# A change to a kernel

A Trainium2 kernel in Tile. Each change is traced through the code before it is run; then its result is given, and at the end why.

## The inputs

The reference program's inputs, by name, type and shape:

~~~text
x: float32 [4, 32, 128, 128]
L0_conv_key_w: float32 [1, 16, 16, 9, 2]
L0_conv_key_skip_w: float32 [1, 16]
L0_conv_key_skip_b: float32 [16]
L0_conv_query_w: float32 [1, 16, 16, 9, 2]
L0_conv_query_skip_w: float32 [1, 16]
L0_conv_query_skip_b: float32 [16]
L0_conv_value_w: float32 [1, 16, 16, 9, 2]
L0_conv_value_skip_w: float32 [1, 16]
L0_conv_value_skip_b: float32 [16]
L0_conv_proj_w: float32 [16, 1, 32, 17, 2]
L0_conv_proj_skip_w: float32 [16, 1]
L0_conv_proj_skip_b: float32 [1]
L0_conv_norm1_g: float32 [1]
L0_conv_norm1_b: float32 [1]
L0_conv_attn_norm_g: float32 [1]
L0_conv_attn_norm_b: float32 [1]
L0_conv_norm2_g: float32 [1]
L0_conv_norm2_b: float32 [1]
L0_conv_mixer_w1: float32 [1, 1, 32, 17, 2]
L0_conv_mixer_skip_w1: float32 [1, 1]
L0_conv_mixer_skip_b1: float32 [1]
L0_conv_mixer_norm_g1: float32 [1]
L0_conv_mixer_norm_b1: float32 [1]
L0_conv_mixer_w2: float32 [1, 1, 32, 17, 2]
L0_conv_mixer_skip_w2: float32 [1, 1]
L0_conv_mixer_skip_b2: float32 [1]
L0_conv_mixer_norm_g2: float32 [1]
L0_conv_mixer_norm_b2: float32 [1]
L0_conv_mixer_out_g: float32 [1]
L0_conv_mixer_out_b: float32 [1]
L0_ffn_W: float32 [128, 128]
L0_ffn_V: float32 [128, 128]
L0_ffn_gamma: float32 [128]
L0_ffn_beta: float32 [128]
L1_conv_bias: float32 [1, 32, 1, 1]
L1_conv_up_filter: float32 [1, 1, 12, 12]
L1_conv_dn_filter: float32 [1, 1, 12, 12]
L1_ffn_W: float32 [128, 128]
L1_ffn_V: float32 [128, 128]
L1_ffn_gamma: float32 [128]
L1_ffn_beta: float32 [128]
~~~

## The kernel

This version passes the check below. Parts that the changes do not touch are left out, as marked.

~~~python
from contextlib import ExitStack, contextmanager
import numpy as np
import concourse.bass as bass
import concourse.tile as tile
from concourse import mybir
from concourse._compat import with_exitstack
from concourse.masks import make_identity
F32 = mybir.dt.float32
AF = mybir.ActivationFunctionType
ALU = mybir.AluOpType
AX = mybir.AxisListType
PSUM = bass.MemoryType.PSUM
P = 128
NB, NT = 4, 32
NH = 16
KH, KW = 32, 17
# ... lines 17 to 153 left out
HEAD_VECTORS = [
    "query_skip_w", "key_skip_w", "value_skip_w", "proj_skip_w",
    "query_skip_b", "key_skip_b", "value_skip_b",
]
SCALARS = [
    "proj_skip_b", "norm1_g", "norm1_b", "attn_norm_g", "attn_norm_b", "norm2_g", "norm2_b",
# ... lines 160 to 163 left out
N_SC = len(HEAD_VECTORS) * NH + len(SCALARS) + NT
C_E = 0
C_DW = C_E + 130
C_CR = C_DW + 96
C_SW = C_CR + 128
# ... lines 169 to 172 left out
C_DCM = C_SIG + 1
C_ID = C_DCM + 1
C_BO = C_ID + 32
C_TW = C_BO + 128
C_TP = C_TW + KW
C_HP = C_TP + 1
C_DB = C_HP + 1
C_N = C_DB + NB
# ... lines 181 to 183 left out
W_N = 5248
def _constants():
    c = np.zeros((P, C_N), np.float64)
    h = np.arange(128)
    kh = np.arange(-16, 16)
    kw = np.arange(KW)
    eh = np.exp(-2j * np.pi * np.outer(h, kh) / 128) / 128
    ew = np.exp(-2j * np.pi * np.outer(h, kw) / 128) / 128
    h2 = np.arange(64)
    k64 = np.arange(-32, 32)
    k33 = np.arange(33)
    c33 = np.where((k33 == 0) | (k33 == 32), 1.0, 2.0)
    rows = np.exp(2j * np.pi * k64 * (h2[:, None, None] / 64 - h[None, :, None] / 128)).sum(-1) / 128
# ... lines 197 to 204 stand in the diff
    c[:, C_CR : C_CR + 64] = cols.real
    c[:, C_CR + 64 : C_CR + 128] = -cols.imag
    twice = np.where(kw == 0, 1.0, 2.0)[:, None]
    sw = twice * np.exp(2j * np.pi * np.outer(kw, h) / 128)
    sh = np.exp(2j * np.pi * np.outer(kh, h) / 128)
    c[0:32, C_EH2 : C_EH2 + 128] = sh.real
    c[32:64, C_EH2 : C_EH2 + 128] = -sh.imag
    c[64:128, C_EH2 : C_EH2 + 128] = c[0:64, C_EH2 : C_EH2 + 128]
    c[:, C_SIG] = 1.0
    c[:, C_TW : C_TW + KW] = twice[:, 0]
    c[:, C_HP] = 1.0
    c[0::32, C_HP] = 0.5
    for b in range(NB):
        o = 32 * b
        c[o : o + KW, C_SW : C_SW + 128] = sw.real
        c[o : o + KW, C_SW + 128 : C_SW + 256] = sw.imag
# ... lines 221 to 224 left out
        c[o : o + 32, C_DB + b] = 1.0
        c[o, C_DCM] = 1.0
        c[o : o + 32, C_ID : C_ID + 32] = np.eye(32)
        c[o : o + 32, C_BO + o : C_BO + o + 32] = 1.0
        c[o : o + KW, C_TP] = twice[:, 0]
    return np.ascontiguousarray(c.astype(np.float32))
# ... lines 231 to 243 left out
):
    nc = tc.nc
    mm = nc.tensor.matmul
    tt = nc.vector.tensor_tensor
    stt = nc.vector.scalar_tensor_tensor
    ts = nc.vector.tensor_scalar
    keep = ctx.enter_context(tc.tile_pool(name="keep", bufs=1))
    l0 = ctx.enter_context(ExitStack())
    first = l0.enter_context(tc.tile_pool(name="first", bufs=1))
    small = l0.enter_context(tc.tile_pool(name="small0", bufs=3))
    XA = keep.tile([P, NB, NT, P], F32, name="XA")
    WXY = keep.tile([P, 4 * P * TP * NB + 2048], F32, name="WXY")
    WX = WXY[:, : 4 * P * TP * NB].rearrange("p (o h n) -> p o h n", o=4, h=P)
    cst = first.tile([P, C_N], F32, name="cst")
    sc = keep.tile([P, N_SC], F32, name="sc")
    fw = keep.tile([P, 2, 258], F32, name="fw")
    ident = keep.tile([P, P], F32, name="ident")
    make_identity(nc, ident)
    mean_mat = keep.tile([P, P], F32, name="mean_mat")
    nc.vector.memset(mean_mat, 1.0 / P)
# ... lines 264 to 271 left out
    def head(name):
        o = HEAD_VECTORS.index(name) * NH
        return sc[:, o : o + NH]
    def scalar(name):
        o = len(HEAD_VECTORS) * NH + SCALARS.index(name)
        return sc[:, o : o + 1]
    def token_bias(t):
        o = len(HEAD_VECTORS) * NH + len(SCALARS) + t
        return sc[:, o : o + 1]
    def per_head(v):
        return v.unsqueeze(2).broadcast_to([P, NH, NT])
    def per_token(v):
        return v.unsqueeze(1).broadcast_to([P, NH, NT])
    def halves(n, k):
        e = [n * i // k for i in range(k + 1)]
        return [slice(a, b) for a, b in zip(e, e[1:])]
    dcm = cst[:, C_DCM : C_DCM + 1]
# ... lines 289 to 294 left out
    def rsqrt_of(pool, o, v, eps, n):
        e, q, d = (pool.tile([P, NT], F32, tag=f"rq_{k}", name=f"rq_{k}")[:, :n] for k in "eqd")
        nc.vector.tensor_scalar_add(e, v, eps)
        nc.scalar.activation(q, e, AF.Sqrt)
        nc.vector.reciprocal(o, q)
        stt(d, o, -0.5, o, ALU.mult, ALU.mult)
        tt(d, d, e, ALU.mult)
        stt(o, d, 1.5, o, ALU.add, ALU.mult)
# ... lines 303 to 322 left out
    class Inputs:
# ... lines 324 to 333 left out
        def prepare(self):
# ... lines 335 to 337 left out
        def normalised(self, t, r, n, vector=True):
            xn = self.wk.tile([P, NB, P], F32, tag="xn", name="xn")
            for b in range(NB):
                if vector and b % 2 == 0:
                    ts(xn[:, b, :], XA[:, b, t, :], r(b), n(b), ALU.mult, ALU.add)
                else:
                    nc.scalar.activation(xn[:, b, :], XA[:, b, t, :], AF.Identity, bias=n(b), scale=r(b))
            return xn
        def turn(self, xn):
            p = self.ps_t.tile([P, NB, P], F32, tag=self.tags[0], name="ps_xt")
            for b in range(NB):
                nc.tensor.transpose(p[:, b, :], xn[:, b, :], ident)
            return p
        def transposed(self, xn):
            return self.turned(self.turn(xn))
        def turned(self, p):
            xt = self.wk.tile([P, NB, P], F32, tag="xt", name="xt")
            nc.scalar.copy(xt, p)
            return xt
        def multiply(self, t, xt):
            self.held[t] = self.ps_w.tile([P, NB, P], F32, tag=self.tags[1], name="ps_wx")
            mm(self.held[t], self.t[:, 0, :], xt, start=True, stop=True)
        def product_stats(self, t):
            nc.vector.bn_stats(self.stats[:, t, :], self.held[t].rearrange("p b w -> p (b w)"))
        def product_copy(self, t):
            j = t % TP * NB
            nc.scalar.copy(WX[:, t // TP, :, j : j + NB], self.held[t].rearrange("p b w -> p w b"))
# ... lines 365 to 368 left out
    def forward_cols(a1, n, ps):
        p = ps.tile([P, 512], F32, tag="big", name="ps_pf")[:, : 2 * n].rearrange("p (r n) -> p r n", r=2)
        dr, di, ndi = (cst[:, C_DW + 32 * i : C_DW + 32 * i + 32] for i in range(3))
        for out_, w, part, first_ in ((0, dr, 0, True), (0, ndi, 1, False), (1, di, 0, True), (1, dr, 1, False)):
            for b in range(NB):
                mm(p[32 * b : 32 * b + 32, out_, :], w, a1(part, b), start=first_, stop=not first_)
        return p
    def inverse_columns(g, ps, sb):
        p1 = [ps.tile([P, 4, P], F32, tag=f"inv1{k}", name="ps_inv1") for k in range(2)]
        for i in range(4):
            for k in range(2):
                for b in (0, 2, 1, 3):
                    q = slice(32 * b, 32 * b + 32)
                    mm(p1[b // 2][64 * (b % 2) : 64 * (b % 2) + 64, i, :], g(q, i, 1 - k),
                       cst[q, C_SW + 128 * k : C_SW + 128 * k + 128], start=(k == 0), stop=(k == 1))
            if i % 2 == 1:
                yield None
        Q = [sb.tile([P, 4, P], F32, tag=f"invq{k}", name="invq") for k in range(2)]
        for k in range(2):
            nc.scalar.copy(Q[k], p1[k])
            yield Q
    def inverse_rows(Q, b0, ps):
        out_ = []
        for b in (b0, b0 + 1):
            q = slice(64 * (b % 2), 64 * (b % 2) + 64)
            p2 = ps.tile([P, 512], F32, tag="big", name="ps_inv2").rearrange("p (i w) -> p i w", w=P)
            mm(p2, cst[q, C_EH2 : C_EH2 + 128], Q[b0 // 2][q], start=True, stop=True)
# ... lines 396 to 398 left out
    def in_order(*more):
        traced = nc.cur_bb.bb.instructions
        n, last = len(traced), {}
        yield
        E = mybir.EngineType
        for i in traced[n:]:
            if i.engine in (E.PE, E.DVE, E.Activation, E.Pool, *more):
                if i.engine in last:
                    tc.add_manual_dep(
                        i, last[i.engine].name,
                        mybir.DependencyInfo(mybir.DependencyClass.NoSync, mybir.DependencyReason.DATA),
                        reason="in_order")
                last[i.engine] = i
# ... lines 412 to 420 left out
    ones_sq = mw.tile([P, P], F32, name="ones_sq")
    nc.vector.memset(ones_sq, 1.0)
    att = l0.enter_context(ExitStack())
    aw = att.enter_context(tc.tile_pool(name="attw", bufs=1))
    KQ, WQ = 16, 9
    MQ = KQ * WQ
    HB = 16
    Drep = WXY[:, 0:4352].rearrange("p (g k r j w) -> p g k r j w", k=8, r=2, j=4, w=KW)
    Mrep = WXY[:, 4352:5504].rearrange("p (g k r m) -> p g k r m", k=8, r=2, m=MQ // 8)
    m1T = WXY[:, 5504:6592].rearrange("p (a b c) -> p a b c", b=KH, c=KW)
    Frep = WXY[:, 6592:10944].rearrange("p (b k r j w) -> p b k r j w", b=NB, k=8, r=2, j=4)
    CTbd = WXY[:, 10944:11072]
    PTs = WXY[:, 11072:12096].rearrange("p (a b c) -> p a b c", b=4, c=P)
# ... lines 434 to 444 stand in the diff
    tm = WXY[:, 16384 : 16384 + 8 * MQ].rearrange("p (g r m) -> p g r m", g=4, r=2)
    early = ExitStack()
    psa = early.enter_context(tc.tile_pool(name="psa", bufs=2, space=PSUM))
    psb = early.enter_context(tc.tile_pool(name="psb", bufs=3, space=PSUM))
# ... lines 449 to 455 stand in the diff
    Wv = WXY[:H, : 6 * KH * NH].rearrange("p (w r k) -> p w r k", w=3, r=2)
    skips = wp.tile([P, 4], F32, name="skips")
    def load(b, t0):
        nc.sync.dma_start(XA[:, b, t0 : t0 + TC, :], x[b, t0 : t0 + TC].rearrange("t h w -> h t w"))
    load(0, 0)
    load(0, TC)
    nc.scalar.dma_start(W.rearrange("p w r k -> p (w r k)"), spec[:, W_QA:W_VA])
    nc.sync.dma_start(cst[:, :C_SW], consts[:, :C_SW])
    for v in range(4):
        nc.gpsimd.dma_start(skips[:, v : v + 1], scal[v * NH : v * NH + NH].unsqueeze(0).broadcast_to([8, NH]))
    load(0, 2 * TC)
    load(0, 3 * TC)
    taps_in = []
# ... lines 469 to 475 left out
    nc.sync.dma_start(cst[:, C_SW:], consts[:, C_SW:])
# ... lines 477 to 479 left out
    nc.gpsimd.memset(CTbd, 0.0)
    nc.gpsimd.tensor_copy(rep4, cst[:, C_ID : C_ID + 32].unsqueeze(1).broadcast_to([P, 4, 32]))
    dram = early.enter_context(tc.tile_pool(name="replicas", bufs=1, space=bass.MemoryType.DRAM))
    def weights():
        mw_, mp_ = skips[:, 2:3], skips[:, 3:4]
        def hermitian(wr, wi, d, dm):
            tt(d, wr[:, 31:0:-1], wr[:, 1:], ALU.subtract)
# ... lines 487 to 491 left out
        def turned_weights(w, n, name):
            p = big(name).rearrange("p (a w) -> p a w", w=H)
            for r in range(2):
                for j in range(n):
                    nc.tensor.transpose(p[:, n * r + j], w[:, r, P * j : P * j + P], ident[0:H, 0:H])
            return p[:, : 2 * n]
        def mirrors(p, w, n):
            for r in range(2):
                for j in range(n):
                    nc.tensor.transpose(p[:, n * r + j : n * r + j + 1], w[0:1, r, P * j : P * j + P], ident[0:1, 0:1])
        def real_weights(w, m, n):
            tt(w[:, :n, 0], w[:, :n, 0], m[:, :n], ALU.add)
            tt(w[:, n:, 0], w[:, n:, 0], m[:, n:], ALU.subtract)
            ts(w[:, :, 0], w[:, :, 0], 0.5, None, ALU.mult)
            return w[:, :n], w[:, n:]
        def everywhere(t, dst, name):
            n = t.shape[1]
            d = dram.tile([NH, 8, n], F32, name=name)
            nc.sync.dma_start(d.rearrange("h k n -> k h n"), t)
            for h in range(4):
                nc.sync.dma_start(dst[32 * h : 32 * h + 32],
                                  d[h::4].rearrange("g k n -> g (k n)").unsqueeze(0).broadcast_to([32, 4, 8 * n]))
        QK = wp.tile([P, 2, 4, WQ], F32, name="QK")
        m = wp.tile([P, 2, 4], F32, name="mQK")
        pm_ = big("ps_mir")
        for i in range(2):
            p = turned_weights(W[:, 2 * i], 2, "ps_qk")
            mirrors(pm_[:, 4 * i : 4 * i + 4], W[:, 2 * i + 1], 2)
            nc.scalar.copy(QK[:, i], p[:, :, :WQ])
        nc.scalar.copy(m, pm_[:, :8].rearrange("p (i a) -> p i a", i=2))
# ... lines 522 to 525 left out
        stt(t1, qr, sq, kr, ALU.add, ALU.mult)
        tt(t2, qi, ki, ALU.mult)
        tt(t1, t1, t2, ALU.add)
        stt(Mx[:, 0:2], qr, sk, t1, ALU.mult, ALU.add)
        stt(t1, qr, sq, ki, ALU.add, ALU.mult)
        stt(t2, kr, sk, qi, ALU.add, ALU.mult)
        tt(Mx[:, 2:4], t1, t2, ALU.subtract)
# ... lines 533 to 542 left out
        yield True
        hermitian(Wv[:, 2, 0].rearrange("p (k h) -> p k h", h=NH), Wv[:, 2, 1].rearrange("p (k h) -> p k h", h=NH),
# ... lines 545 to 555 left out
        (vr, vi), (pr, pi) = real_weights(VP[:, 0], mv, 4), (VP[:, 1, :4], VP[:, 1, 4:])
# ... lines 557 to 584 left out
    def filters():
# ... lines 586 to 591 left out
        for k in range(2):
# ... lines 593 to 600 left out
            nc.vector.tensor_reduce(rsum, F, AX.X, ALU.add)
            rows = small_([n, n, 2], "frows")
            tt(rows, ident[0:n, 0:n].unsqueeze(2).broadcast_to([n, n, 2]),
               rsum.unsqueeze(1).broadcast_to([n, n, 2]), ALU.mult)
            yield True
            p = big("ps_f")
            mm(p[:n, 0:24], ones_sq[0:n, 0:n], fsq[:, 0:2, :].rearrange("p a b -> p (a b)"), start=True, stop=True)
            mm(p[:n, 24 : 24 + 2 * n], ones_sq[0:n, 0:n], rows.rearrange("p a b -> p (a b)"), start=True, stop=True)
            sums = small_([n, 24 + 2 * n], "sums")
            nc.vector.tensor_copy(sums, p[:n, : 24 + 2 * n])
            yield True
            total = small_([n, 2], "total")
            nc.vector.tensor_reduce(total, sums[:, :24].rearrange("p (a b) -> p a b", a=2), AX.X, ALU.add)
            bound = small_([n, 1], "bound")
            tt(bound, total[:, 0:1], total[:, 0:1], ALU.mult)
            stt(bound, bound, FILTER_TOL * FILTER_TOL, total[:, 1:2], ALU.mult, ALU.mult)
            d = small_([n, 2, 12], "fd")
            tt(d, rsum.unsqueeze(2).broadcast_to([n, 2, 12]), sums[:, :12].unsqueeze(1).broadcast_to([n, 2, 12]),
               ALU.mult)
            stt(d, F, total[:, 0:1], d, ALU.mult, ALU.subtract)
            tt(d, d, d, ALU.mult)
            ts(d, d, bound, None, ALU.is_le)
            nc.vector.tensor_reduce(ok[:n, 2 + k : 3 + k], d.rearrange("p r b -> p (r b)"), AX.X, ALU.add)
            yield True
# ... lines 625 to 627 left out
            nc.vector.reciprocal(total[:, 0:1], total[:, 0:1])
# ... lines 629 to 642 left out
            yield True
        nc.gpsimd.dma_start(hankel[:, P - 1 - PAD : P + PAD], taps)
        yield True
    with (
        tc.tile_pool(name="a1", bufs=2) as a1p,
        tc.tile_pool(name="sco", bufs=1) as sp,
    ):
        rv4 = WXY[:, 17536:18048].rearrange("p (b q t) -> p b q t", b=NB, q=4)
        factors = {}
        def stats(k, n):
            b, t0 = k // 2, HB * (k % 2)
            m = n * HB
            st = a1p.tile([P, NT, 6], F32, name="st")[:, :m]
            for i in range(m):
                nc.vector.bn_stats(st[:, i, :], XA[:, b, t0 + i, :])
                if i % 4 == 3:
                    yield True
            mean, var, r, nmr = (sm([P, NT], f"p1_{k}")[:, :m] for k in "mvrn")
            row_stats(st, m, mean, var)
            rsqrt_of(a1p, r, var, 1e-6, m)
            stt(nmr, mean, -1.0, r, ALU.mult, ALU.mult)
            tt(var, var, r, ALU.mult)
            tt(rv4[:, b, :, t0 : t0 + m], var.unsqueeze(1).broadcast_to([P, 4, m]),
               r.unsqueeze(1).broadcast_to([P, 4, m]), ALU.mult)
            for j in range(n):
                q = slice(HB * j, HB * j + HB)
                factors[k + j] = r[:, q], nmr[:, q]
            yield True
        def normalise(k, images):
            b, t0 = k // 2, HB * (k % 2)
            r, nmr = factors[k]
            for i in images:
                u = XA[:, b, t0 + i, :]
                if i % 8 not in (1, 4, 6):
                    nc.scalar.activation(u, u, AF.Identity, bias=nmr[:, i : i + 1], scale=r[:, i : i + 1])
                else:
                    ts(u, u, r[:, i : i + 1], nmr[:, i : i + 1], ALU.mult, ALU.add)
        def transform(k):
            b, t0 = k // 2, HB * (k % 2)
            if t0 == 0:
                pfs[b] = ps1.tile([P, NT, 16], F32, tag="pf", name="ps_pf")
            A1 = a1p.tile([P, HB, 130], F32, name="A1")
            normalise(k, range(0, 3))
            for n, j in enumerate(range(0, HB, 3)):
                m = min(3, HB - j)
                normalise(k, range(j + 3, min(j + 6, HB)))
# ... lines 689 to 698 stand in the diff
                for g in range(4):
                    half, r = divmod(g, 2)
                    w = (di if r else dr) if part == 0 else (dr if r else ndi)
# ... lines 702 to 713 stand in the diff
            nc.sync.dma_start(normed[n0 : n0 + HB].rearrange("n h w -> h n w"), XA[:, b, t0 : t0 + HB, :])
            yield True
        def scores(b):
            FF = sp.tile([P, 2, 16, NT], F32, tag="KM", name="FF")
            Fe, F4 = FF[:, 0], FF[:, 1]
            nc.scalar.copy(Fe.rearrange("p k t -> p t k"), pfs.pop(b))
            nc.vector.transpose(F4.rearrange("p k w -> p (k w)"), Fe.rearrange("p k t -> p (k t)"))
            yield True
            for g in range(4):
                half, r = divmod(g, 2)
                q = slice(32 * g, 32 * g + 32)
                p = big("ps_fr")[:, : 16 * KW].rearrange("p (k w) -> p k w", w=KW)
                mm(p, rep4[q].rearrange("p h s -> p (h s)"), F4[q, :, :KW], start=True, stop=True)
                nc.scalar.copy(Frep[:, b, :, r, 2 * half : 2 * half + 2].rearrange("p k j w -> p j k w"),
                               p.rearrange("p (j k) w -> p j k w", k=8))
                if g % 2 == 1:
                    yield True
            FK = sp.tile([P, 2, MQ], F32, tag="FK", name="FK")
# ... lines 732 to 734 left out
            KM = sp.tile([P, 4, 2, MQ], F32, tag="KM", name="KM")
            def times(o, x_, r):
                tt(o.rearrange("p g (k m) -> p g k m", k=8), Mrep[:, :, :, x_],
                   FK[:, r].rearrange("p (k m) -> p k m", k=8).unsqueeze(1).broadcast_to([P, 4, 8, MQ // 8]), ALU.mult)
            times(KM[:, :, 0], 0, 0)
            times(KM[:, :, 1], 0, 1)
            yield True
            p = big("ps_fq")
            for k in range(3):
                nc.tensor.transpose(p[:96, 32 * k : 32 * k + 32], fk[0:32, 96 * k : 96 * k + 96], ident[0:32, 0:32])
            FQ = sp.tile([96, 3, 32], F32, tag="FQ", name="FQ")
            nc.scalar.copy(FQ, p[:96, :96].rearrange("p (k t) -> p k t", k=3))
            times(tm[:, :, 0], 1, 1)
            times(tm[:, :, 1], 1, 0)
            yield True
            tt(KM[:, :, 0], KM[:, :, 0], tm[:, :, 0], ALU.subtract)
            tt(KM[:, :, 1], KM[:, :, 1], tm[:, :, 1], ALU.add)
            yield True
            KT = sp.tile([96, 3, 4, P], F32, tag="KT", name="KT")
            keys[0] = KT
            for k in range(3):
                p = big("ps_kt").rearrange("p (g n) -> p g n", g=4)
                for g in range(4):
                    nc.tensor.transpose(p[:96, g], KM[:, g].rearrange("p r m -> p (r m)")[:, 96 * k : 96 * k + 96], ident)
# ... lines 759 to 774 stand in the diff
        for k in range(2):
            for _ in stats(k, 1):
                pass
# ... lines 778 to 862 stand in the diff
    psm = mixing.enter_context(tc.tile_pool(name="psm", bufs=4, space=PSUM))
    squares = late.tile([P, NT], F32, name="squares")
    junk = late.tile([P, 512], F32, name="junk")
    pms = {}
    def mix(k):
        pms[k] = psm.tile([P, 512], F32, tag="pm", name="pm")
        mm(pms[k], CTbd, XR[:, 4 * k : 4 * k + 4, :].rearrange("p h w -> p (h w)"), start=True, stop=True)
    def mix_copy(k):
        nc.scalar.copy(XR[:, 4 * k : 4 * k + 4, :].rearrange("p h w -> p (h w)"), pms[k])
        if (4 * k + 4) % ROWS == 0:
            h = slice(4 * k + 4 - ROWS, 4 * k + 4)
            nc.sync.dma_start(mixed[:, h, :], XR[:, h, :])
    def mix_square(k):
        nc.scalar.activation(junk, pms.pop(k), AF.Square, accum_out=squares[:, k : k + 1])
    FmT = late.tile([P, 2 * KH, KW], F32, name="FmT")
    def mixed_coefficients():
        for q in halves(8, 3):
            n = q.stop - q.start
            p = psm.tile([P, 512], F32, tag="pm", name="ps_cf")[:, : 8 * n * KW].rearrange("p (a w) -> p a w", w=KW)
            for b in range(NB):
                c = slice(32 * b, 32 * b + 32)
                mm(p[c], CTbd[c, c], Frep[c, b, q].rearrange("p k r j w -> p (k r j) w"), start=True, stop=True)
            for r in range(2):
                nc.scalar.copy(FmT.rearrange("p (r j k) w -> p r k j w", r=2, k=8)[:, r, q],
# ... lines 887 to 893 left out
    def norms(np_, psn):
# ... lines 895 to 908 left out
        def weighted(o, total, t):
            nc.vector.tensor_reduce(o, t, AX.X, ALU.add)
            stt(o, total, 2.0, o, ALU.mult, ALU.subtract)
# ... lines 912 to 923 left out
        def FU():
            tt(FuT, Fm, Ym, ALU.add)
            stt(FuT[:, :, 0, 0], YT[:, :, 0, 0], -0.5, FuT[:, :, 0, 0], ALU.mult, ALU.add)
# ... lines 927 to 929 left out
        def D(k):
            tt(GT[:, k], GT[:, k], V2[:, k], (ALU.subtract, ALU.add)[k])
# ... lines 932 to 959 left out
        def WV():
            if redo is not None:
                inputs.prepare()
        def GI():
            ts(gI, ident, scalar("attn_norm_g"), None, ALU.mult)
        def EQ():
            nc.vector.tensor_reduce(total, squares, AX.X, ALU.add)
        def CH():
            stt(var, total, 1.0 / P**2, var, ALU.mult, ALU.add)
            ts(vs[:, 1:2], var, g2e, 1e-10, ALU.mult, ALU.add)
            stt(vs[:, 2:3], vs[:, 1:2], 1e-5, v0, ALU.mult, ALU.add)
# ... lines 971 to 973 left out
        def E1():
            stt(e1, rs[:, 2:3], vs[:, 1:2], rs[:, 1:2], ALU.mult, ALU.mult)
            ts(factors[:, 4:36], cst[:, C_ID : C_ID + 32], e1, scalar("mixer_norm_g1"), ALU.mult, ALU.mult)
        def BC():
            mm(e2[:, 64:96], cst[:, C_BO : C_BO + 128], factors[:, 4:36], start=True, stop=True)
        def H0():
            first_mixer(slice(0, TM), e2[:, 64:96])
            nc.vector.tensor_copy(factors[:, 4:36], e2[:, 64:96])
            stt(factors[:, 0:1], rs[:, 1:2], scalar("norm2_g"), scalar("attn_norm_g"), ALU.mult, ALU.mult)
            nc.vector.tensor_copy(factors[:, 1:2], rs[:, 0:1])
            tt(factors[:, 2:3], vs[:, 0:1], rs[:, 0:1], ALU.mult)
        def N0():
            nc.scalar.mul(H1[:, 0, :, 0:TM], H1[:, 2, :, 0:TM], -1.0)
        work = {"K": K, "KG": KG, "KN": KN, "FU": FU, "P": P_, "D": D, "GS": GS, "G0": G0, "W0": W0,
                "HM": HM, "TG": TG, "VA": VA, "VB": VB, "VS": VS, "VC": VC, "W1": W1, "TY": TY, "WT": WT,
                "WV": WV, "GI": GI, "M": mix, "C": mix_copy, "S": mix_square, "EQ": EQ, "XB": images_back, "CH": CH, "PW": PW,
# ... lines 990 to 999 left out
    def first_mixer(t, e):
        n = t.stop - t.start
        h, y = (v[:, 1:3, :, t].rearrange("p r k t -> p (r k) t") for v in (H1, Y3))
        tt(h, h, e[:, t].unsqueeze(1).broadcast_to([P, 2 * KH, n]), ALU.mult)
        stt(h, y, scalar("mixer_skip_w1"), h, ALU.mult, ALU.add)
    YT = late.tile([P, 2, KH, 32], F32, name="YT")
    nc.gpsimd.memset(YT[:, :, :, KW:], 0.0)
    with (
        tc.tile_pool(name="df", bufs=8) as dfp,
        tc.tile_pool(name="psy", bufs=1, space=PSUM) as psy,
    ):
        ys = [psy.tile([P, 8, 2 * KW], F32, name=f"ps_y{k}") for k in range(4)]
        df, steps = {}, [(g, x_) for g in range(4) for x_ in range(2)]
        def weighted(n, b):
            g, x_ = steps[n]
            t = dfp.tile([P, 2, KH * KW], F32, name="df")
            tt(
                t.rearrange("p r (k m) -> p r k m", k=8),
                Drep[:, g, :, x_].rearrange("p k j w -> p k (j w)").unsqueeze(1).broadcast_to([P, 2, 8, 4 * KW]),
                Frep[:, b].rearrange("p k r j w -> p r k (j w)"), ALU.mult)
            df[n, b] = t.rearrange("p r (k m) -> p r k m", k=8)
        def summed(n, k):
            g, x_ = steps[n]
            r, half = divmod(k, 2)
# ... lines 1024 to 1030 stand in the diff
                if piece == "CF":
                    mixed_coefficients()
                    continue
                name = piece.rstrip("0123456789.")
                {"F": weighted, "Y": summed, "M": mix, "C": mix_copy, "S": mix_square}[name](
                    *map(int, piece[len(name) :].split(".")))
        for k in range(4):
            r, half = divmod(k, 2)
            dst = YT[:, r, 16 * half : 16 * half + 16, :KW].rearrange("p (j k) w -> p k j w", k=8)
            src_ = ys[k].rearrange("p k (j w) -> p k j w", j=2)
            if k % 2 == 0:
                nc.vector.tensor_copy(dst, src_)
            else:
                nc.scalar.copy(dst, src_)
        nc.vector.memset(YT[:, 0, 16, 0:1], 0.0)
    with (
        tc.tile_pool(name="nrm", bufs=1) as np_,
        tc.tile_pool(name="psn", bufs=1, space=PSUM) as psn,
# ... lines 1049 to 1051 left out
    with (
        tc.tile_pool(name="m1", bufs=1) as m1,
        tc.tile_pool(name="m2", bufs=2) as m2,
        tc.tile_pool(name="ps4", bufs=4, space=PSUM) as ps4,
        tc.tile_pool(name="ps4s", bufs=1, space=PSUM) as ps4s,
        tc.tile_pool(name="psf", bufs=1, space=PSUM) as psf,
    ):
# ... lines 1059 to 1073 left out
        st1, A, pf, zst, zd, sq, parts, sums_, sa = ({} for _ in range(9))
        vec, FH, Q, p2, fst, rs, norm, xn, ps_x, xt = ({} for _ in range(10))
        pool, pools = nc.gpsimd.tensor_tensor, nc.gpsimd.tensor_scalar
        last = chunks - 1
# ... lines 1078 to 1081 left out
        def first_halves(g, t0):
            return inverse_columns(lambda q, i, k: g(q, t0 + i, slice(k, k + 2)), ps4s, m2)
# ... lines 1084 to 1086 left out
        def of_tokens(c):
            return slice(c * TM, (c + 1) * TM)
        spread = WXY[:, 64 : 64 + 2 * P + NT]
        def AD(c, k):
            for n in range(2):
                ts(spread[:, n * P : n * P + P], ident, factors[:, n : n + 1], None, ALU.mult)
            ts(spread[:, 2 * P :], cst[:, C_ID : C_ID + 32], factors[:, 2:3], None, ALU.mult)
        def AP(c, k):
            sums_["ab"] = p = psf.tile([P, 512], F32, tag="t", name="ps_ab")[:, : 2 * P + NT]
            mm(p[:, : 2 * P], ones_sq, spread[:, : 2 * P], start=True, stop=True)
            mm(p[:, 2 * P :], cst[:, C_BO : C_BO + 128], spread[:, 2 * P :], start=True, stop=True)
        def AC(c, k):
            p = sums_.pop("ab")
            nc.scalar.copy(aB, p[:, :P])
            nc.scalar.copy(r1B, p[:, P : 2 * P])
            nc.scalar.copy(q1L, p[:, 2 * P :])
        def HR(c, k):
            first_mixer(slice(TM, NT), factors[:, 4:36])
        def HN(c, k):
            nc.gpsimd.tensor_scalar(H1[:, 0, :, TM:], H1[:, 2, :, TM:], -1.0, None, ALU.mult)
        def FHI(c, k):
            if k == "a":
                FH[c] = first_halves(lambda q, t, k: H1[q, k, :, t].rearrange("p r k -> p (r k)"), c * TM)
            next(FH[c])
        def QI(c, k):
            Q[c] = next(FH[c])
# ... lines 1113 to 1126 left out
            p = ps4.tile([P, 512], F32, tag="big", name="ps_st1").rearrange("p (t k) -> p t k", k=64)
# ... lines 1128 to 1155 left out
        def M1(c, k):
            s_ = sq.pop(c)
            tt(s_[:, 0], s_[:, 0], s_[:, 1], ALU.add)
            pq = m1.tile([P, 2, TM, KH], F32, tag="pq", name="pq")
# ... lines 1160 to 1288 left out
        def XN(c, k):
            if c < last:
                j, half = int(k[0]), k[1]
                images = [(b, j, j * NB + b, b) for b in ((0, 1) if half == "a" else (2, 3))]
                *_, r, o = norm[c, ""]
            else:
                b0, i0, half = int(k[0]), int(k[1]), k[2]
# ... lines 1296 to 1330 left out
            nc.scalar.activation(m1.tile([P, 1], F32, name="one"), bsum, AF.Sigmoid, scale=0.0)
# ... lines 1332 to 1347 left out
    def sequential():
        nonlocal small
        small = ctx.enter_context(tc.tile_pool(name="small1", bufs=3))
        xtp = ctx.enter_context(tc.tile_pool(name="xtp", bufs=1))
# ... lines 1352 to 1438 left out
        with tc.tile_pool(name="stage", bufs=1) as stage:
# ... lines 1440 to 1489 left out
    def parallel():
        nonlocal small
        small = ctx.enter_context(tc.tile_pool(name="small1", bufs=3))
        xtp = ctx.enter_context(tc.tile_pool(name="xtp", bufs=1))
# ... lines 1494 to 1499 left out
        class Recurrence(Inputs):
# ... lines 1501 to 1505 left out
            def scan(self, after=None):
# ... lines 1507 to 1513 left out
                G = rest[:, 1024 : 1024 + QS * P].rearrange("p (q n) -> p q n", q=QS)
                nc.gpsimd.memset(G[:, 0, 0:NB], 0.0)
                last = xtp.tile([P, NT * NB], F32, name="last")
                ys = {}
                with tc.tile_pool(name="ps_s", bufs=1, space=PSUM) as ps_s:
# ... lines 1519 to 1554 left out
            def check(self):
                last, G, prev = self.ends
# ... lines 1557 to 1574 left out
        with tc.tile_pool(name="ps_f", bufs=1, space=PSUM) as ps_f:
# ... lines 1576 to 1579 left out
        with (
            tc.tile_pool(name="cv", bufs=2) as cv,
            tc.tile_pool(name="cv3", bufs=3) as cv3,
            tc.tile_pool(name="ps_r", bufs=1, space=PSUM) as ps_r,
            tc.tile_pool(name="ps_d", bufs=1, space=PSUM) as ps_d,
            tc.tile_pool(name="ps_e", bufs=1, space=PSUM) as ps_e,
            tc.tile_pool(name="ps_k", bufs=2, space=PSUM) as ps_k,
            in_order(mybir.EngineType.SP),
        ):
# ... lines 1589 to 1615 left out
            def scales(tag, groups):
                def piece(q):
                    m, e, r, o = held[tag, q]
                    nc.gpsimd.tensor_tensor(r, e, neg_half[:, : groups[q] * NB], ALU.pow)
                return piece
# ... lines 1621 to 1646 left out
            def in_rounds(name, pool, products):
                def piece(n):
                    def run(u):
                        if n == 0:
                            banks[name, u] = pool(u).tile([P, 2, 4 * P], F32, tag="x", name=f"ps_{name}")
                        last = {}
                        for i, j, dst, data, taps in products(u, banks[name, u], n):
                            m = mm(dst, data, taps, start=(n == 0 and (i, j) not in last), stop=(n == 1),
                                   skip_group_check=True)
# ... lines 1656 to 1804 left out
        rows = XA.rearrange("p b t w -> p (b t) w")
# ... lines 1806 to 1812 left out
        with (
            tc.tile_pool(name="outp", bufs=3) as outp,
            tc.tile_pool(name="ps_t", bufs=2, space=PSUM) as ps_t,
            tc.tile_pool(name="ps_l", bufs=1, space=PSUM) as ps_l,
# ... lines 1817 to 1850 left out
        with tc.tile_pool(name="ps_c", bufs=1, space=PSUM) as ps_c:
# ... lines 1852 to 1947 left out
~~~

## The check

Each version is built for the chip and then run in the instruction-level simulator with its race detector on. The run must end, and the outputs must be finite and agree with the reference within bounds. A version can fail by a data race, a semaphore race, a deadlock, NaN or inf, wrong values, a read of memory that it has not written, or a refusal by the build. The simulator fills memory that was never written with NaN and refuses most reads of bytes that still belong to an earlier tile. Tile gives a tile its slot at its first write; tiles of one tag take their slots in the order in which the code first writes them, while other ready work may be reordered; a deadlock over slots is found when the kernel is built.

## Change 1, to the kernel above

~~~diff
--- before.py
+++ after.py
@@ -197,8 +197,11 @@
     cols = (c33 * np.exp(2j * np.pi * k33 * (h2[None, :, None] / 64 - h[:, None, None] / 128))).sum(-1) / 128
     c[:, C_E : C_E + 32] = eh.real
     c[:, C_E + 32 : C_E + 64] = eh.imag
-    c[:, C_E + 64 : C_E + 128] = rows.real.T
-    c[:, C_E + 128 : C_E + 130] = rows.imag.T[:, :2]
+    turn = 2 * np.pi * np.outer(h2, np.arange(1, 32)) / 64
+    basis = np.concatenate([(h2[:, None] % 2 == np.arange(2)) / np.sqrt(32), np.cos(turn) / np.sqrt(32),
+                            np.sin(turn) / np.sqrt(32)], 1)
+    c[:, C_E + 64 : C_E + 128] = rows.real.T @ basis
+    c[:, C_E + 128 : C_E + 130] = (rows.imag.T @ basis)[:, :2]
     c[:, C_DW : C_DW + KW] = ew.real
     c[:, C_DW + 32 : C_DW + 32 + KW] = ew.imag
     c[:, C_DW + 64 : C_DW + 64 + KW] = -ew.imag
@@ -434,11 +437,7 @@
     scratch = att.enter_context(tc.tile_pool(name="scratch", bufs=1, space=bass.MemoryType.DRAM))
     normed, mixed = (scratch.tile([P, P, P], F32, name=k) for k in ("normed", "mixed"))
     XR = XA.rearrange("p b t w -> p (b t) w")
-    gram = aw.tile([P, NT], F32, name="gram")
     s4 = aw.tile([P, NB], F32, name="s4")
-    sT = aw.tile([P, 1], F32, name="sT")
-    sL = aw.tile([P, NT], F32, name="sL")
-    sTL = aw.tile([P, NT], F32, name="sTL")
     ndcm = aw.tile([P, 1], F32, name="ndcm")
     rep4 = WXY[:, 12096:12224].rearrange("p (a b) -> p a b", b=32)
     Rn = WXY[:, 12288 : 12288 + 32 * P].rearrange("p (h n) -> p h n", n=P)
@@ -449,7 +448,7 @@
     ps1 = early.enter_context(tc.tile_pool(name="ps1", bufs=1, space=PSUM))
     def big(name):
         return psb.tile([P, 512], F32, tag="big", name=name)
-    psc = ps1.tile([P, NH, NT], F32, name="psc")
+    psc = ps1.tile([P, NB, 4, NT], F32, name="psc")
     wp = early.enter_context(tc.tile_pool(name="wprep", bufs=1))
     H = 32
     W = WXY[:H, 0 : 8 * 16 * NH].rearrange("p (w r k) -> p w r k", w=4, r=2)
@@ -689,10 +688,7 @@
                 p = psa.tile([P, 3, 130], F32, tag="st1", name="ps_st1")
                 for i in range(m):
                     mm(p[:, i, :], XA[:, b, t0 + j + i, :], cst[:, C_E : C_E + 130], start=True, stop=True)
-                if n % 3 == 0:
-                    nc.vector.tensor_copy(A1[:, j : j + m, :], p[:, :m])
-                else:
-                    nc.scalar.copy(A1[:, j : j + m, :], p[:, :m])
+                nc.scalar.copy(A1[:, j : j + m, :], p[:, :m])
                 yield True
             dr, di, ndi = (cst[:, C_DW + 32 * i : C_DW + 32 * i + 32] for i in range(3))
             for part in range(2):
@@ -702,12 +698,11 @@
                     mm(pfs[b][32 * g : 32 * g + 32, t0 : t0 + HB, :], w,
                        A1[:, :, 32 * part + 16 * half : 32 * part + 16 * half + 16], start=(part == 0), stop=(part == 1))
             p = big("ps_pr").rearrange("p (j k) -> p j k", k=32)
-            for part in range(2):
-                for half in range(2):
-                    q = slice(64 * half, 64 * half + 64)
-                    a = (A1[:, :, 64 + 32 * half : 96 + 32 * half] if part == 0 else
-                         A1[:, :, 128:130].unsqueeze(2).broadcast_to([P, HB, 16, 2]))
-                    mm(p[q], cst[:, C_CR + 64 * part : C_CR + 64 * part + 64], a, start=(part == 0), stop=(part == 1))
+            for half in range(2):
+                mm(p[64 * half : 64 * half + 64], cst[:, C_CR : C_CR + 64], A1[:, :, 64 + 32 * half : 96 + 32 * half],
+                   start=True, stop=True)
+            mm(p[0:64, :, 0:2], cst[:, C_CR + 64 : C_CR + 128], A1[:, :, 128:130], start=False, stop=True,
+               skip_group_check=True)
             dst = Rn[:, :, b * NT + t0 : b * NT + t0 + HB].rearrange("p h j -> p j h")
             nc.scalar.copy(dst, p)
             n0 = b * NT + t0
@@ -759,16 +754,86 @@
                 nc.scalar.copy(KT[:, k], p[:96])
                 yield True
             for k in range(3):
-                mm(psc[32 * b : 32 * b + 32].rearrange("p h s -> p (h s)"), FQ[:, k, :],
-                   KT[:, k].rearrange("p g n -> p (g n)"), start=(k == 0), stop=(k == 2))
-            yield True
-        pg = ps1.tile([P, 64], F32, tag="pg", name="pg")
-        def grams(k):
-            q = slice(64 * k, 64 * k + 64)
-            for h in range(32):
-                mm(pg[q], Rn[:, h, q], Rn[:, h, q], start=(h == 0), stop=(h == 31))
-                if h % 8 == 7:
-                    yield True
+                for g in range(4):
+                    mm(psc[32 * g : 32 * g + 32, b].rearrange("p q s -> p (q s)"), FQ[:, k, :], KT[:, k, g],
+                       start=(k == 0), stop=(k == 2))
+            yield True
+        pg = ps1.tile([P, 9, NT], F32, tag="pg", name="pg")
+        def gram(b):
+            q = slice(32 * b, 32 * b + 32)
+            for i in range(8):
+                for g in range(4):
+                    mm(pg[32 * g : 32 * g + 32, b], Rn[:, 8 * g + i, q], Rn[:, 8 * g + i, q],
+                       start=(i == 0), stop=(i == 7))
+            part = sp.tile([P, NT], F32, tag="part", name="part")
+            nc.scalar.copy(part, pg[:, b])
+            yield True
+            mm(pg[:, 4 + b], rep4.rearrange("p a t -> p (a t)"), part, start=True, stop=True)
+            yield True
+        wqk, heads, sTL, pv_ = (sp.tile(n_, F32, name=k_) for n_, k_ in (
+            ([P, 4], "wqk"), ([P, 4, NT], "heads"), ([P, NB, NT], "sTL"), ([P, NH], "pv_")))
+        def scales():
+            p = big("ps_s4")[:, :NB]
+            for b in range(NB):
+                mm(p[:, b : b + 1], rv4[:, b].rearrange("p q t -> p (q t)"), mean_mat[:, 0:1], start=True, stop=True)
+            nc.vector.tensor_copy(s4, p)
+            rsqrt_of(a1p, s4, s4, 1e-5, NB)
+            ts(s4, s4, scalar("norm1_g"), None, ALU.mult)
+            yield True
+            sd = sp.tile([P, NB, NT], F32, name="sd")
+            each = s4.unsqueeze(2).broadcast_to([P, NB, NT])
+            tt(sd, cst[:, C_ID : C_ID + 32].unsqueeze(1).broadcast_to([P, NB, NT]), each, ALU.mult)
+            p = big("ps_sl")[:, : NB * NT].rearrange("p (b t) -> p b t", b=NB)
+            mm(p.rearrange("p b t -> p (b t)"), cst[:, C_BO : C_BO + 128], sd.rearrange("p b t -> p (b t)"),
+               start=True, stop=True)
+            tt(sTL, p, each, ALU.mult)
+            yield True
+            for g in range(4):
+                h, q = slice(4 * g, 4 * g + 4), slice(32 * g, 32 * g + 32)
+                stt(wqk[q], head("query_skip_w")[q, h], 1.0 / 64, head("key_skip_w")[q, h], ALU.mult, ALU.mult)
+            yield True
+            tt(pv_, head("proj_skip_w"), head("value_skip_w"), ALU.mult)
+            pq = sp.tile([P, 4, 4], F32, name="pq")
+            tt(pq, pv_.rearrange("p (g q) -> p g q", g=4),
+               cst[:, C_DB : C_DB + 4].unsqueeze(1).broadcast_to([P, 4, 4]), ALU.mult)
+            pg_ = sp.tile([P, 4], F32, name="pg_")
+            nc.vector.tensor_reduce(pg_, pq, AX.X, ALU.add)
+            yield True
+            tt(heads, cst[:, C_ID : C_ID + 32].unsqueeze(1).broadcast_to([P, 4, NT]),
+               pg_.unsqueeze(2).broadcast_to([P, 4, NT]), ALU.mult)
+            nc.scalar.activation(sp.tile([P, 1], F32, name="one"), pg_[:, 0:1], AF.Exp, scale=0.0)
+            yield True
+        def attend(b):
+            def by_head(v):
+                return v.unsqueeze(2).broadcast_to([P, 4, NT])
+            def by_token(v):
+                return v.unsqueeze(1).broadcast_to([P, 4, NT])
+            Pm = sp.tile([P, 4, NT], F32, tag="Pm", name="Pm")
+            mx = sp.tile([P, 4], F32, tag="mx", name="mx")
+            tt(Pm, by_head(wqk), by_token(pg[:, 4 + b]), ALU.mult)
+            tt(Pm, Pm, psc[:, b], ALU.add)
+            tt(Pm, Pm, by_token(sTL[:, b]), ALU.mult)
+            nc.vector.tensor_reduce(mx, Pm, AX.X, ALU.max)
+            tt(Pm, Pm, by_head(mx), ALU.subtract)
+            yield True
+            nc.scalar.activation(Pm, Pm, AF.Exp)
+            nc.vector.tensor_reduce(mx, Pm, AX.X, ALU.add)
+            nc.vector.reciprocal(mx, mx)
+            tt(Pm, Pm, by_head(mx), ALU.mult)
+            yield True
+            p = big("ps_pt")[:, :P]
+            nc.tensor.transpose(p, Pm.rearrange("p q s -> p (q s)"), ident)
+            ts(PTs[:, 0, b], p, s4[:, b : b + 1], None, ALU.mult)
+            nc.scalar.mul(PTs[:, 1, b], PTs[:, 0, b], -1.0)
+            yield True
+            q = slice(32 * b, 32 * b + 32)
+            for g in range(4):
+                mm(pg[q, 8], heads[:, g], PTs[:, 0, b, 32 * g : 32 * g + 32], start=(g == 0), stop=(g == 3))
+            tt(CTbd[q, q], pg[q, 8], cst[q, C_ID : C_ID + 32], ALU.add)
+            yield True
+        def attention(b):
+            yield from scores(b)
+            yield from gram(b)
         pfs, keys = {}, {}
         prepare = weights()
         extra = filters() if redo is not None else None
@@ -778,85 +843,31 @@
             if k == 0:
                 next(prepare)
         before = ahead = None
-        halfway = grams(0)
+        def softmaxes():
+            yield from scales()
+            for b in range(NB - 1):
+                yield from attend(b)
+        softmax = softmaxes()
         for k in range(2 * NB):
             if k % 2 == 0:
                 for _ in ahead or ():
                     pass
                 ahead = stats(k + 2, 2) if k + 2 < 2 * NB else None
             for _ in transform(k):
-                for other in (ahead, prepare if k > 2 else None, before, halfway if k == 5 else None, extra if k > 4 else None):
+                for other in (ahead, prepare if k > 2 else None, before, softmax if k > 5 else None):
                     if other is not None:
                         next(other, None)
             if k % 2 == 1:
+                last = attention(k // 2)
+                next(last)
                 for _ in before or ():
                     pass
-                before = scores(k // 2)
-                next(before)
+                before = last
         for h in range(0, P, ROWS):
             nc.sync.dma_start(XR[:, h : h + ROWS, :], normed[:, h : h + ROWS, :])
-        p = big("ps_s4")[:, :NB]
-        for b in range(NB):
-            mm(p[:, b : b + 1], rv4[:, b].rearrange("p q t -> p (q t)"), mean_mat[:, 0:1], start=True, stop=True)
-        nc.vector.tensor_copy(s4, p)
-        rsqrt_of(a1p, s4, s4, 1e-5, NB)
-        ts(s4, s4, scalar("norm1_g"), None, ALU.mult)
-        for _ in range(5):
-            next(before)
-        for _ in grams(1):
-            pass
-        for _ in before:
-            pass
-        nc.scalar.activation(a1p.tile([96, 1], F32, name="one"), keys[0][:, 2, 3, P - 1 : P], AF.Exp, scale=0.0)
-        for _ in prepare:
-            pass
-        for _ in extra or ():
-            pass
-        d4 = sp.tile([P, NB], F32, name="d4")
-        tt(d4, s4, cst[:, C_DB : C_DB + NB], ALU.mult)
-        nc.vector.tensor_reduce(sT, d4, AX.X, ALU.add)
-        sd = sp.tile([P, NT], F32, name="sd")
-        ts(sd, cst[:, C_ID : C_ID + 32], sT, None, ALU.mult)
-        for b in range(NB):
-            q = slice(32 * b, 32 * b + 32)
-            nc.scalar.copy(gram[q, :], pg[q, 32 * (b % 2) : 32 * (b % 2) + 32])
-        p = big("ps_sl")[:, :NT]
-        mm(p, cst[:, C_BO : C_BO + 128], sd, start=True, stop=True)
-        nc.vector.tensor_copy(sL, p)
-        ts(sTL, sL, sT, None, ALU.mult)
-        wqk = sp.tile([P, NH], F32, name="wqk")
-        tt(wqk, head("query_skip_w"), head("key_skip_w"), ALU.mult)
-        ts(wqk, wqk, 1.0 / 64, None, ALU.mult)
-        Pm = sp.tile([P, NH, NT], F32, tag="KM", name="Pm")
-        tt(Pm, per_head(wqk), per_token(gram), ALU.mult)
-        tt(Pm, Pm, psc, ALU.add)
-        tt(Pm, Pm, per_token(sTL), ALU.mult)
-        mx = sp.tile([P, NH], F32, name="mx")
-        nc.vector.tensor_reduce(mx, Pm, AX.X, ALU.max)
-        tt(Pm, Pm, per_head(mx), ALU.subtract)
-        nc.scalar.activation(Pm, Pm, AF.Exp)
-        nc.vector.tensor_reduce(mx, Pm, AX.X, ALU.add)
-        nc.vector.reciprocal(mx, mx)
-        tt(Pm, Pm, per_head(mx), ALU.mult)
-        p = big("ps_pt").rearrange("p (g n) -> p g n", g=4)
-        for g in range(4):
-            nc.tensor.transpose(p[:, g], Pm[:, 4 * g : 4 * g + 4, :].rearrange("p h s -> p (h s)"), ident)
-        tt(PTs[:, 0].rearrange("p g (b t) -> p g b t", b=NB), p.rearrange("p g (b t) -> p g b t", b=NB),
-           s4.unsqueeze(1).unsqueeze(3).broadcast_to([P, 4, NB, NT]), ALU.mult)
-        nc.scalar.mul(PTs[:, 1], PTs[:, 0], -1.0)
-        pv_ = sp.tile([P, NH], F32, name="pv_")
-        tt(pv_, head("proj_skip_w"), head("value_skip_w"), ALU.mult)
-        Pv = sp.tile([P, NH, NT], F32, tag="KT", name="Pv")
-        tt(Pv, Pm, per_head(pv_), ALU.mult)
-        C = sp.tile([P, NT], F32, name="C")
-        nc.vector.tensor_reduce(C, Pv.rearrange("p h s -> p s h"), AX.X, ALU.add)
-        CT = sp.tile([P, NT], F32, name="CT")
-        tt(C, C, sL, ALU.mult)
-        tt(C, C, cst[:, C_ID : C_ID + 32], ALU.add)
-        nc.vector.transpose(CT, C)
-        for b in range(NB):
-            q = slice(32 * b, 32 * b + 32)
-            nc.vector.tensor_copy(CTbd[q, 32 * b : 32 * b + 32], CT[q])
+        for other in (softmax, before, attend(NB - 1), prepare, extra):
+            for _ in other or ():
+                pass
     early.close()
     mixing = att.enter_context(ExitStack())
     late = mixing.enter_context(tc.tile_pool(name="late", bufs=1))
@@ -1024,7 +1035,7 @@
             m = slice(2 * KW * half, 2 * KW * (half + 1))
             for b in range(NB):
                 c = slice(32 * b, 32 * b + 32)
-                mm(ys[k][c], PTs[:, 1 if (x_ == 1 and r == 0) else 0, g, c],
+                mm(ys[k][c], PTs[:, 1 if (x_ == 1 and r == 0) else 0, b, 32 * g : 32 * g + 32],
                    df[n, b][:, r ^ x_, :, m], start=(n == 0), stop=(n == len(steps) - 1))
         with in_order():
             for piece in SUMS.split():
~~~

### Trace

1. The diff, hunk by hunk.
- Constants: the `rows` columns of `cst` are multiplied by `basis`; shapes are unchanged.
- `gram`, `sT`, `sL`, `sTL` leave pool `aw`.
- `psc` becomes [P, NB, 4, NT], 512 fp32, one bank.
- All `A1` copies go to ScalarE.
- The `ps_pr` matmuls become two full groups and one `start=False` matmul on `p[0:64, :, 0:2]`.
- `scores` writes `psc` per quadrant g and column block b. `pg` becomes [P, 9, NT]. `gram`, `scales`, `attend`, `attention` are new, with tags `part`, `Pm`, `mx`.
- The driver loop interleaves `softmax` for k > 5 and starts `attention(k // 2)` before draining `before`.
- `summed` reads `PTs` by b, then g.

2. Constants. `basis` has 2 + 31 + 31 = 64 columns. Each parity column has 32 ones over sqrt(32); cosines and sines of frequency 1..31 have squared norm 32. The basis is orthonormal, so Gram products are kept. Each exponential sum splits into a real paired part and the lone k = -32 term, whose imaginary part is proportional to (-1)^h2. That lies in the two parity columns, so `[:, :2]` keeps all of it.

3. `ps_pr`. Half 0 starts on quadrants 0-1 and writes all 512 columns; half 1 does so on quadrants 2-3. The Trainium skill, "PSUM — Partial Sum Buffer", states that a starting matmul clears the written-bits of the whole 2 KiB bank on the quadrants it writes, and that a non-starting matmul adds where the bit is set and overwrites where it is clear. Half 1 leaves quadrants 0-1 set, so the third matmul adds into columns 0:2 of each j. That is the intended imaginary correction.

4. `psc` and `pg` bits. In `scores(b)` each quadrant gets k = 0 (start), 1, 2 with no yield between, so no foreign start falls inside. In `gram(b)` the 32 matmuls are likewise contiguous. Then `mm(pg[:, 4 + b], rep4..., part, start=True)` sums the four quadrants of `part` and replicates the result. Later starts clear bits and leave data, so `pg[:, 4 + b]` and `psc[:, b]` stay readable. The `pg[q, 8]` group depends on `PTs`, while a gram group may be ready at the same time in the same bank. The `pg` matmuls write one tile, and in traced order the groups do not interleave. Whether the scheduler could separate them is not shown by the printed lines. `pg` is 9 × 32 × 4 = 1152 bytes, one bank; the count is psa 2 + psb 3 + `psc`, `pf`, `pg` = 8.

5. Trace order in the driver: does a reader get traced before its writer? Yields in `transform`: `range(0, 16, 3)` gives 6, and the final one makes 7. Yields in `scores`: 1 after the transpose, 2 in the g loop, 1 after `times(KM...)`, 1 after `times(tm...)`, 1 after the subtract, 3 for `KT`, 1 after `psc`: 10, unless lines 732-734, left out, add one. `gram` adds 2, so `attention` has 12.
- k = 1: `next(last)` for b = 0, `before` is None.
- k = 2, 3: 14 calls drain the remaining 11 of attention(0).
- k = 3: `next(last)` writes `FF` of scores(1) after all of attention(0).
- k = 4, 5 drain attention(1).
- k = 6, 7 drain attention(2); `next(last)` for b = 3 follows.
The early `next(last)` therefore never writes tag `KM` ahead of the previous image's `KM` use. No slot cycle arises in `sp` with `bufs=1`.

6. `softmax` timing. `scales` has 5 yields and each `attend` 4. k = 6 gives 7 calls: scales and two parts of attend(0). `rv4` for b = 3 comes from `stats(6, 2)`, drained at the head of k = 6 by `for _ in ahead or ()`, before `scales` reads it. k = 7 gives calls 8-14: the end of attend(0), attend(1) on calls 10-13, and the first part of attend(2) on call 14. attention(2) finished on its 11th call, three calls earlier, so `psc[:, 2]` and `pg[:, 6]` are written. The tail order is `softmax`, `before` (attention(3)), `attend(3)`, which puts each writer first.

7. `prepare` moved? It still advances for k > 2, 7 calls per k, with `before` after it in the tuple. `Mrep` is read on attention(0)'s call 3 at k = 2, before any further `prepare` call beyond the one at k = 0. The count of yields is unchanged from the passing loop for this read, and the lines of `weights` that fill `Mrep` relative to its first yield are left out. The diff alters neither side of that order.

8. Scores layout. `KM[:, g]` has partitions (h', s) with head = 4h' + g, from `d[h::4]` giving g-index j for head h + 4j. Corrected: `dst[32h:32h+32]` holds heads h + 4g, so partition block q and index g give head 4g + q. The old `psc` column (g, q, s) is head 4g + q, in agreement. The new `psc[32g + t, b, q, s]` is head 4g + q. `wqk[q-block g]` takes `head(...)[q, 4g:4g+4]`, which matches; all three operands start on the same partition.

9. Scales. `s4[(q, t), b]` is replicated over q by `rv4`. `sd[(g, t), b, s] = δ(t, s) · s4[t, b]`; the block-ones matmul gives `s4[s, b]`; times `each` gives s_t · s_s, the old `sTL`. `rsqrt_of(a1p, s4, s4, ...)` is unchanged. `tt(sTL, p, each)` has one PSUM input.

10. `heads`. `pq[p, g, q] = pv_[4g + q] · cst[p, C_DB + q]`, nonzero where p lies in block q. Reducing over X gives `pg_[(q, s), g] = pv[4g + q]`. `heads[(q, s), g, s'] = δ(s, s') · pv[4g + q]`.

11. `attend`. `Pm` is [(g, t), q, s]; its transpose is [(q, s), (g, t)], scaled by `s4[(q, s), b]` = s_s, as the old `PTs`. `PTs[:, 0, b, 32g:32g+32]` is [(q, s), t], and `summed` now indexes it so. `mm(pg[q, 8], heads[:, g], ...)` gives out[s', t] = Σ pv · P[t, s'] · s_s', which is the old `CT` before the identity. The four g matmuls start at g = 0 and accumulate. `tt(CTbd[q, q], pg[q, 8], cst[q, C_ID...])` adds the symmetric identity, with one PSUM and one SBUF input. `CTbd` was zeroed by `nc.gpsimd.memset`.

12. Aliasing in `WXY`. `PTs` (11072:12096) and `CTbd` (10944:11072) are now written earlier; they overlap neither `W` (below 2048), `Wv` (below 3072), `Frep` (ends 10944), `rep4` (starts 12096) nor `Rn`. `extra` now runs only in the tail; its consumers come after `early.close()`. Tag `big` has 3 slots, and each new tile is read before its generator yields. `p[:, b:b+1]` in `ps_s4` is old code. SBUF growth in `sp` is a few KiB at most, and the total cannot be formed. `pg_` and `pv_` are distinct names.

13. Weighing. No certain fault was found. The riskiest new access is attend(2) reading `psc[:, 2]` and `pg[:, 6]` at k = 7; the yield count, with `before` ahead of `softmax` in the tuple, puts the writes three calls earlier. Lesser risks are the shared `pg` bank holding several groups, and SBUF space. The version is expected to pass.

Verdict before the run: it passes the check (chance of passing: 72 in 100).

### Result

The version passed the check.

## Why change 1 passed

A near version read memory that it had not written, or went out of bounds:

~~~text
RuntimeError: Attempt to read data for sbuf tensor wqk_161 (id: 32) accessed memory that's uninitialized
~~~

From that version to this one:

~~~diff
--- before.py
+++ after.py
@@ -835,5 +835,4 @@
             yield from scores(b)
             yield from gram(b)
-            yield from attend(b)
         pfs, keys = {}, {}
         prepare = weights()
@@ -844,5 +843,10 @@
             if k == 0:
                 next(prepare)
-        before = ahead = scaling = None
+        before = ahead = None
+        def softmaxes():
+            yield from scales()
+            for b in range(NB - 1):
+                yield from attend(b)
+        softmax = softmaxes()
         for k in range(2 * NB):
             if k % 2 == 0:
@@ -850,7 +854,6 @@
                     pass
                 ahead = stats(k + 2, 2) if k + 2 < 2 * NB else None
-                scaling = scales() if k == 4 else scaling
             for _ in transform(k):
-                for other in (ahead, prepare if k > 2 else None, before, scaling, before if k > 3 else None):
+                for other in (ahead, prepare if k > 2 else None, before, softmax if k > 5 else None):
                     if other is not None:
                         next(other, None)
@@ -858,11 +861,10 @@
                 last = attention(k // 2)
                 next(last)
-                for other in (before, scaling if k > 4 else None):
-                    for _ in other or ():
-                        pass
+                for _ in before or ():
+                    pass
                 before = last
         for h in range(0, P, ROWS):
             nc.sync.dma_start(XR[:, h : h + ROWS, :], normed[:, h : h + ROWS, :])
-        for other in (before, prepare, extra):
+        for other in (softmax, before, attend(NB - 1), prepare, extra):
             for _ in other or ():
                 pass
~~~

The change holds because every value that `attend` reads is written earlier in traced order. The fragile read is `tt(Pm, by_head(wqk), by_token(pg[:, 4 + b]), ALU.mult)`. Its only writer for `wqk` is the `stt(wqk[q], ...)` loop in `scales`. The rule comes from the code and the message: a read traced before its tile's first write has no write to wait on and finds bytes that this tile has not written.

The near version chained `yield from attend(b)` into `attention`, and created `scales()` only at `k == 4`. With 12 yields in `scores` and `gram`, attention(0) had 11 left after `next(last)` at k = 1. The 14 calls of k = 2 and 3 pass them, so attend(0) was traced during k = 3, and `for other in (before, ...)` drained the rest. `scaling` was still None. The message names `wqk`, which is the first input of the first instruction of `attend`.

In the passing version `softmaxes` runs `yield from scales()` before any `attend(b)`, in one generator, so `wqk`, `sTL`, `s4` and `heads` are written first. `softmax if k > 5` starts it after `ahead` is drained at k = 6, when `rv4` is complete for all b. The tail puts `attend(NB - 1)` after `softmax` and `before`. On a chip the near version would likely compute with stale bytes; not run.

The trace in hindsight. Step 6 decided it by ordering `scales` before each `attend`, though it never named `wqk` as the read at risk; step 13 ranked `psc[:, 2]` and `pg[:, 6]` first.

The opening formula of step 8, head = 4h' + g, is false: `d[h::4]` puts head h + 4g in partition block h at index g, as the step itself then corrects.

Steps 5 and 6 rested on left-out lines for the yield counts, step 7 for the writer of `Mrep`, and step 12 for the consumers of `extra` and the SBUF total. Step 4 left the scheduling of the `pg` groups open. The pass settles, for the build and the simulator, that space sufficed, that the shared `pg` bank raised no error, and that the schedule produced right values.

To carry over. When interleaved generators are rearranged, count the yields and find, for each tile a consumer generator reads, the call on which its writer is traced. What a shared set-up generator writes must be traced before the first consumer reads it, which chaining both in one generator guarantees for the consumers in that chain.
